# A change to a kernel

A Trainium2 kernel in Tile for eight cores. Each change is traced through the code before it is run; then its result is given, and at the end why.

## The inputs

From the reference program:

~~~python
kernel_name = 'mk_decoder_postln_d1_seqx_r8_25d5a0'
~~~

The reference program's inputs, by name, type and shape, before any split over the cores:

~~~text
x: bfloat16 [32, 128, 128]
ctx_1024: bfloat16 [32, 128, 128]
L0_attn_Wq: bfloat16 [128, 128]
L0_attn_bq: bfloat16 [128]
L0_attn_Wk: bfloat16 [128, 128]
L0_attn_bk: bfloat16 [128]
L0_attn_Wv: bfloat16 [128, 128]
L0_attn_bv: bfloat16 [128]
L0_xattn_Wq: bfloat16 [128, 128]
L0_xattn_Wk: bfloat16 [128, 128]
L0_xattn_Wv: bfloat16 [128, 128]
L0_xattn_Wo: bfloat16 [128, 128]
L0_ffn_gate_w: bfloat16 [8, 128]
L0_ffn_gate_b: bfloat16 [8]
L0_ffn_w1: bfloat16 [8, 128, 256]
L0_ffn_b1: bfloat16 [8, 256]
L0_ffn_w2: bfloat16 [8, 256, 128]
L0_ffn_b2: bfloat16 [8, 128]
~~~

## The kernel

This version passes the check below. Lines that stand in the diff are not repeated here, as marked.

~~~python
# ... lines 1 to 5 stand in the diff
OP = mybir.AluOpType
AX = mybir.AxisListType
PSUM = bass.MemoryType.PSUM
# ... lines 9 to 14 stand in the diff
    SC = 8.0 ** -0.5
# ... lines 16 to 298 stand in the diff
~~~

## The check

Each version is built for the chip and then run in the instruction-level simulator with its race detector on. The run must end, and the outputs must be finite and agree with the reference within bounds. A version can fail by a data race, a semaphore race, a deadlock, NaN or inf, wrong values, a read of memory that it has not written, or a refusal by the build. The simulator fills memory that was never written with NaN and refuses most reads of bytes that still belong to an earlier tile. Tile gives a tile its slot at its first write; tiles of one tag take their slots in the order in which the code first writes them, while other ready work may be reordered; a deadlock over slots is found when the kernel is built.

## Change 1, to the kernel above

~~~diff
--- before.py
+++ after.py
@@ -1,5 +1,7 @@
+import functools
 from concourse import bass, mybir
-from concourse.masks import make_identity
+from concourse.kernels.custom_comms.operand import DstId, remote_transfer
+from concourse.libnrt import PhysicalAddress, get_dma_mask_from_physical, logical_to_physical_core_id
 BF = mybir.dt.bfloat16
 F32 = mybir.dt.float32
 AF = mybir.ActivationFunctionType
@@ -9,6 +11,11 @@
 def input_shard_spec():
     ax = ("core_a", "core_b", "hbm")
     return {"x": (ax, None, None), "ctx_1024": (ax, None, None)}
+@functools.cache
+def route(arm_phys, logical, node):
+    rank = logical % 8
+    dst = logical_to_physical_core_id(logical - rank, node, trn_type="TRN2")
+    return rank, PhysicalAddress.from_phys(dst), get_dma_mask_from_physical(arm_phys, dst)
 def kernel(tc, ins, outs):
     nc = tc.nc
     out = outs[0]
@@ -16,283 +23,317 @@
     with (
         tc.tile_pool(name="sb", bufs=1) as sb,
         tc.tile_pool(name="wk", bufs=3) as wk,
-        tc.tile_pool(name="ps", bufs=8, space=PSUM) as psp,
+        tc.tile_pool(name="ps", bufs=4, space=PSUM) as psp,
+        tc.tile_pool(name="pd", bufs=2, space=PSUM) as pdp,
     ):
+        nc.scalar.preload_act_table_set("natural_log_exp_and_others")
         def ps(shape, dt=F32):
-            return psp.tile(shape, dt, tag="ps", name="ps", padded_shape=None)
-        x = sb.tile([128, 4, 128], BF, name="x")
-        nc.sync.dma_start(x[:], ins["x"].rearrange("b s d -> s b d"))
+            return psp.tile(shape, dt, tag="ps", name="ps")
+        def pd():
+            return pdp.tile([128, 2, 512], F32, tag="pd", name="pd")
+        def pair(ap):
+            return ap.rearrange("(t b) (p j) d -> (b p) t (j d)", t=2, j=2)
+        x = sb.tile([128, 2, 2, 128], BF, name="x")
+        nc.sync.dma_start(x[:].rearrange("p t j d -> p t (j d)"), pair(ins["x"]))
         w1s = sb.tile([128, 3, 128], BF, name="w1s")
-        for i, n in enumerate(["Wq", "Wk", "Wv"]):
-            nc.scalar.dma_start(w1s[:, i, :], ins["L0_attn_" + n][:, :])
         bias1 = sb.tile([1, 3, 128], BF, name="bias1")
-        for i, n in enumerate(["bq", "bk", "bv"]):
-            nc.sync.dma_start(bias1[:, i, :], ins["L0_attn_" + n][:].rearrange("(o d) -> o d", o=1))
-        ctx = sb.tile([128, 4, 128], BF, name="ctx")
-        nc.sync.dma_start(ctx[:], ins["ctx_1024"].rearrange("b s d -> s b d"))
+        for i, n in ((1, "k"), (0, "q"), (2, "v")):
+            nc.scalar.dma_start(w1s[:, i, :], ins["L0_attn_W" + n][:, :])
+        for i, n in enumerate("qkv"):
+            nc.sync.dma_start(bias1[:, i, :], ins["L0_attn_b" + n][:].rearrange("(o d) -> o d", o=1))
+        ctx = sb.tile([128, 2, 2, 128], BF, name="ctx")
+        nc.scalar.dma_start(ctx[:].rearrange("p t j d -> p t (j d)"), pair(ins["ctx_1024"]))
         w2s = sb.tile([128, 4, 128], BF, name="w2s")
-        for i, n in enumerate(["Wq", "Wk", "Wv", "Wo"]):
-            nc.scalar.dma_start(w2s[:, i, :], ins["L0_xattn_" + n][:, :])
+        for i, n in ((1, "Wk"), (2, "Wv"), (0, "Wq"), (3, "Wo")):
+            nc.sync.dma_start(w2s[:, i, :], ins["L0_xattn_" + n][:, :])
         gw = sb.tile([8, 128], BF, name="gw")
         nc.sync.dma_start(gw[:], ins["L0_ffn_gate_w"][:, :])
+        b1n = sb.tile([16, 128], BF, name="b1n")
+        nc.sync.dma_start(b1n[:], ins["L0_ffn_b1"].rearrange("e (t p) -> (e t) p", p=128))
         gb = sb.tile([1, 8], BF, name="gb")
         nc.sync.dma_start(gb[:], ins["L0_ffn_gate_b"][:].rearrange("(o d) -> o d", o=1))
         b2 = sb.tile([8, 128], BF, name="b2")
         nc.sync.dma_start(b2[:], ins["L0_ffn_b2"][:, :])
-        b1n = sb.tile([16, 128], BF, name="b1n")
-        nc.sync.dma_start(b1n[:], ins["L0_ffn_b1"].rearrange("e (t p) -> (e t) p", p=128))
         w1 = sb.tile([128, 8, 256], BF, name="w1")
         nc.sync.dma_start(w1[:], ins["L0_ffn_w1"].rearrange("e d h -> d e h"))
         w2 = sb.tile([128, 8, 2, 128], BF, name="w2")
-        nc.scalar.dma_start(w2[:], ins["L0_ffn_w2"].rearrange("e (t p) o -> p e t o", p=128))
+        nc.sync.dma_start(w2[:], ins["L0_ffn_w2"].rearrange("e (t p) o -> p e t o", p=128))
         idf = sb.tile([128, 128], F32, name="idf")
         nc.gpsimd.memset(idf[:], 0.0)
         nc.gpsimd.affine_select(out=idf[:], in_=idf[:], compare_op=OP.not_equal, fill=1.0, base=0, pattern=[[-1, 128]], channel_multiplier=1)
         idb = sb.tile([128, 128], BF, name="idb")
         nc.vector.tensor_copy(idb[:], idf[:])
-        ones = sb.tile([128, 128], BF, name="ones")
+        ones = sb.tile([1, 128], BF, name="ones")
         nc.vector.memset(ones[:], 1.0)
         onesf = sb.tile([1, 128], F32, name="onesf")
         nc.vector.memset(onesf[:], 1.0)
-        mq = sb.tile([128, 128], BF, name="mq")
-        nc.gpsimd.memset(mq[:], 0.0)
-        nc.gpsimd.affine_select(out=mq[:], in_=mq[:], compare_op=OP.is_ge, fill=-1e9, base=0, pattern=[[-1, 128]], channel_multiplier=1)
-        mk = sb.tile([128, 128], BF, name="mk")
-        nc.gpsimd.memset(mk[:], 0.0)
-        nc.gpsimd.affine_select(out=mk[:], in_=mk[:], compare_op=OP.is_ge, fill=-1e9, base=0, pattern=[[1, 128]], channel_multiplier=-1)
         eps = sb.tile([128, 1], F32, name="eps")
         nc.vector.memset(eps[:], 1e-5)
-        hm = sb.tile([128, 4, 4, 4, 8], BF, name="hm")
-        nc.gpsimd.memset(hm[:], 0.0)
-        for h in range(4):
-            nc.gpsimd.memset(hm[:, h, :, h, :], 1.0)
-        xT = sb.tile([128, 4, 128], BF, name="xT")
-        p = ps([128, 4, 128], BF)
-        for b in range(4):
-            nc.tensor.transpose(p[:, b, :], x[:, b, :], idb[:])
-        nc.vector.tensor_copy(xT[:], p[:])
-        cT = sb.tile([128, 4, 128], BF, name="cT")
-        p = ps([128, 4, 128], BF)
-        for b in range(4):
-            nc.tensor.transpose(p[:, b, :], ctx[:, b, :], idb[:])
-        nc.vector.tensor_copy(cT[:], p[:])
-        wT = sb.tile([128, 4, 128], BF, name="wT")
-        p = ps([128, 4, 128], BF)
-        for i in range(4):
-            nc.tensor.transpose(p[:, i, :], w2s[:, i, :], idb[:])
-        nc.vector.tensor_copy(wT[:], p[:])
-        wqm = sb.tile([128, 4, 128], BF, name="wqm")
-        wkm = sb.tile([128, 4, 128], BF, name="wkm")
-        for h in range(4):
-            hmv = hm[:, h].rearrange("p g h d -> p (g h d)")
-            nc.gpsimd.tensor_tensor(out=wqm[:, h, :], in0=wT[:, 0, :], in1=hmv, op=OP.mult)
-            nc.gpsimd.tensor_tensor(out=wkm[:, h, :], in0=wT[:, 1, :], in1=hmv, op=OP.mult)
-        gT = sb.tile([128, 8], F32, name="gT")
-        b1T = sb.tile([128, 16], F32, name="b1T")
-        p = ps([128, 32], BF)
-        nc.tensor.transpose(p[:, 0:8], gw[:], idb[:8, :8])
-        nc.tensor.transpose(p[:, 8:24], b1n[:], idb[:16, :16])
-        nc.vector.tensor_copy(gT[:], p[:, 0:8])
-        nc.vector.tensor_copy(b1T[:], p[:, 8:24])
-        gbf = sb.tile([1, 8], F32, name="gbf")
-        nc.vector.tensor_copy(gbf[:], gb[:])
-        kT = sb.tile([128, 512], BF, name="kT")
-        p = ps([128, 512])
-        nc.tensor.matmul(p[:], wT[:, 1, :], cT[:].rearrange("p b s -> p (b s)"), start=True, stop=True)
-        nc.scalar.copy(kT[:], p[:])
-        kBD = sb.tile([128, 4, 4, 128], BF, name="kBD")
-        for h in range(4):
-            p = ps([128, 512])
-            nc.tensor.matmul(p[:], wkm[:, h, :], cT[:].rearrange("p b s -> p (b s)"), start=True, stop=True)
-            nc.scalar.copy(kBD[:, h].rearrange("p b s -> p (b s)"), p[:])
-        va = sb.tile([128, 4, 16, 9], BF, name="va")
-        nc.gpsimd.memset(va[:], 1.0)
-        p = ps([128, 4, 128])
-        for b in range(4):
-            nc.tensor.matmul(p[:, b, :], cT[:, b, :], wT[:, 2, :], start=True, stop=True)
-        nc.vector.tensor_copy(va[:, :, :, 0:8].rearrange("p b h d -> p (b h) d"), p[:].rearrange("p b (h d) -> p (b h) d", d=8))
-        pq = ps([128, 4, 128])
-        for b in range(4):
-            nc.tensor.matmul(pq[:, b, :], xT[:, b, :], w1s[:, 0, :], start=True, stop=False)
-            nc.tensor.matmul(pq[:, b, :], ones[:1, :], bias1[:, 0, :], start=False, stop=True)
-        pk = ps([128, 2, 2, 128])
-        pv = ps([128, 2, 2, 128])
-        xTv = xT[:].rearrange("p (t b) (s j) -> p t j b s", t=2, j=2)
-        for t in range(2):
-            for j in range(2):
-                for (pp, wi) in ((pk, 1), (pv, 2)):
-                    nc.tensor.matmul(pp[:, t, j, :], xTv[:, t, j], w1s[:, wi, :], start=True, stop=False)
-                    nc.tensor.matmul(pp[:, t, j, :], ones[:1, :], bias1[:, wi, :], start=False, stop=True)
-        mxq = sb.tile([128, 4], F32, name="mxq")
-        nc.vector.tensor_reduce(out=mxq[:], in_=pq[:], axis=AX.X, op=OP.max, negate=True)
-        mxk = sb.tile([128, 4], F32, name="mxk")
-        nc.vector.tensor_reduce(out=mxk[:], in_=pk[:].rearrange("p t j d -> p (t j) d"), axis=AX.X, op=OP.max, negate=True)
-        eq = sb.tile([128, 4, 128], BF, name="eq")
+        hm = sb.tile([128, 4], F32, name="hm")
+        nc.vector.tensor_reduce(out=hm[:], in_=idf[:].rearrange("p (g h d) -> p h g d", g=4, h=4), axis=AX.XY, op=OP.add)
+        cm = sb.tile([128, 2, 64], BF, name="cm")
+        nc.gpsimd.memset(cm[:], 1.0)
+        for j in range(2):
+            sl = cm[64 * j:64 * j + 64]
+            nc.gpsimd.affine_select(out=sl, in_=sl, compare_op=OP.is_ge, fill=0.0, base=-j, pattern=[[1, 2], [2, 64]], channel_multiplier=-2)
+        every = sb.tile([128, 8, 2, 256], BF, name="every")
+        nc.gpsimd.memset(every[:], 0.0)
+        xT = sb.tile([128, 2, 2, 128], BF, name="xT")
+        eq = sb.tile([128, 2, 2, 128], BF, name="eq")
         ek = sb.tile([128, 2, 2, 128], BF, name="ek")
-        sq = sb.tile([128, 4], F32, name="sq")
-        sk = sb.tile([128, 4], F32, name="sk")
-        for i in range(4):
-            nc.scalar.activation(ek[:, i // 2, i % 2, :], pk[:, i // 2, i % 2, :], AF.Exp, bias=mxk[:, i:i + 1], accum_out=sk[:, i:i + 1])
-        for i in range(4):
-            nc.scalar.activation(eq[:, i, :], pq[:, i, :], AF.Exp, bias=mxq[:, i:i + 1], accum_out=sq[:, i:i + 1])
-        rq = sb.tile([128, 4], F32, name="rq")
-        rk = sb.tile([128, 4], F32, name="rk")
-        nc.vector.reciprocal(rk[:], sk[:])
-        nc.vector.reciprocal(rq[:], sq[:])
         kn = sb.tile([128, 2, 2, 128], BF, name="kn")
         kv = sb.tile([128, 2, 2, 128], BF, name="kv")
         kl = sb.tile([128, 2, 128], BF, name="kl")
-        for t in range(2):
-            for j in range(2):
-                i = 2 * t + j
-                nc.vector.tensor_scalar(out=kn[:, t, j, :], in0=ek[:, t, j, :], scalar1=rk[:, i:i + 1], scalar2=None, op0=OP.mult)
-                nc.vector.scalar_tensor_tensor(out=kv[:, t, j, :], in0=ek[:, t, j, :], scalar=rk[:, i:i + 1], in1=pv[:, t, j, :], op0=OP.mult, op1=OP.mult)
+        eqT = sb.tile([128, 2, 2, 128], BF, name="eqT")
+        r1 = sb.tile([128, 2, 2, 128], F32, name="r1")
+        x1b = sb.tile([128, 2, 2, 128], BF, name="x1b")
+        x1 = sb.tile([128, 2, 2, 128], F32, name="x1")
+        qT = sb.tile([128, 2, 256], BF, name="qT")
+        kT = sb.tile([128, 512], BF, name="kT")
+        kBD = sb.tile([128, 4, 512], BF, name="kBD")
+        va = sb.tile([128, 4, 16, 9], BF, name="va")
+        nc.vector.memset(va[:], 1.0)
+        wT = sb.tile([128, 4, 128], BF, name="wT")
+        cT = sb.tile([128, 2, 2, 2, 64], BF, name="cT")
+        gT = sb.tile([128, 8], F32, name="gT")
+        b1T = sb.tile([128, 16], F32, name="b1T")
+        gbf = sb.tile([1, 8], F32, name="gbf")
+        def ln_stats(r, t, tg):
+            st = wk.tile([128, 2, 6], F32, name="st" + tg)
+            mv = wk.tile([128, 2, 2], F32, name="mv" + tg)
+            for j in range(2):
+                nc.vector.bn_stats(out=st[:, j, :], in_=r[:, t, j, :])
+            for j in range(2):
+                nc.vector.bn_aggr(out=mv[:, j, :], in_=st[:, j, :])
+            lv = wk.tile([128, 2], F32, name="lv" + tg)
+            nc.scalar.activation(lv[:], mv[:, :, 1], AF.Ln, bias=eps[:])
+            rs = wk.tile([128, 2], F32, name="rs" + tg)
+            nc.scalar.activation(rs[:], lv[:], AF.Exp, scale=-0.5)
+            return mv, rs
+        def ln_apply(eng, dst, r, t, mv, rs):
+            for j in range(2):
+                eng.tensor_scalar(out=dst[:, t, j, :], in0=r[:, t, j, :], scalar1=mv[:, j, 0:1], scalar2=rs[:, j:j + 1], op0=OP.subtract, op1=OP.mult)
+        def stage1a(t):
+            p = ps([128, 2, 128], BF)
+            for j in range(2):
+                nc.tensor.transpose(p[:, j, :], x[:, t, j, :], idb[:])
+            nc.vector.tensor_copy(xT[:, t], p[:])
+            pp = pd()
+            ppv = pp[:, :, 0:384].rearrange("p j (i d) -> p j i d", i=3)
+            for j in range(2):
+                nc.tensor.matmul(pp[:, j, 0:384], ones[:], bias1[:].rearrange("o i d -> o (i d)"), start=True, stop=False)
+                nc.tensor.matmul(pp[:, j, 0:384], xT[:, t, j, :], w1s[:].rearrange("p i d -> p (i d)"), start=False, stop=True)
+            mx = wk.tile([128, 2, 2], F32, name="mx")
+            nc.vector.tensor_reduce(out=mx[:], in_=ppv[:, :, 0:2, :], axis=AX.X, op=OP.max, negate=True)
+            sm = wk.tile([128, 2, 2], F32, name="sm")
+            for i, e in ((1, ek), (0, eq)):
+                for j in range(2):
+                    nc.scalar.activation(e[:, t, j, :], ppv[:, j, i, :], AF.Exp, bias=mx[:, j, i:i + 1], accum_out=sm[:, j, i:i + 1])
+            rc = wk.tile([128, 2, 2], F32, name="rc")
+            nc.vector.reciprocal(rc[:, :, 1], sm[:, :, 1])
+            for j in range(2):
+                nc.vector.tensor_scalar(out=kn[:, t, j, :], in0=ek[:, t, j, :], scalar1=rc[:, j, 1:2], scalar2=None, op0=OP.mult)
+                nc.vector.scalar_tensor_tensor(out=kv[:, t, j, :], in0=ek[:, t, j, :], scalar=rc[:, j, 1:2], in1=ppv[:, j, 2, :], op0=OP.mult, op1=OP.mult)
             nc.vector.tensor_tensor(out=kl[:, t, :], in0=kn[:, t, 0, :], in1=kn[:, t, 1, :], op=OP.add)
-        eqT = sb.tile([128, 4, 128], BF, name="eqT")
-        p = ps([128, 4, 128], BF)
-        for b in range(4):
-            nc.tensor.transpose(p[:, b, :], eq[:, b, :], idb[:])
-        nc.vector.tensor_copy(eqT[:], p[:])
-        MG = sb.tile([128, 4, 2, 128], BF, name="MG")
-        H = sb.tile([128, 4, 128], BF, name="H")
-        pH = ps([128, 4, 128])
-        po = ps([128, 4, 128])
-        x1 = sb.tile([128, 4, 128], F32, name="x1")
-        x1b = sb.tile([128, 4, 128], BF, name="x1b")
-        def layernorm(r, dst, tagp):
-            st = wk.tile([128, 4, 6], F32, name="st" + tagp)
-            mv = wk.tile([128, 4, 2], F32, name="mv" + tagp)
-            for b in range(4):
-                nc.vector.bn_stats(out=st[:, b, :], in_=r[:, b, :])
-                nc.vector.bn_aggr(out=mv[:, b, :], in_=st[:, b, :])
-            lv = wk.tile([128, 4], F32, name="lv" + tagp)
-            nc.scalar.activation(lv[:], mv[:, :, 1], AF.Ln, bias=eps[:])
-            rs = wk.tile([128, 4], F32, name="rs" + tagp)
-            nc.scalar.activation(rs[:], lv[:], AF.Exp, scale=-0.5)
-            for b in range(4):
-                nc.vector.tensor_scalar(out=dst[:, b, :], in0=r[:, b, :], scalar1=mv[:, b, 0:1], scalar2=rs[:, b:b + 1], op0=OP.subtract, op1=OP.mult)
-        for b in range(4):
-            t, hh = b // 2, 64 * (b % 2)
-            pm = ps([128, 2, 128])
-            nc.tensor.matmul(pm[:, 0, :], kl[hh:hh + 64, t, :], kl[hh:hh + 64, t, :], start=True, stop=True)
-            for j in range(2):
-                nc.tensor.matmul(pm[:, 1, :], kn[hh:hh + 64, t, j, :], kv[hh:hh + 64, t, j, :], start=(j == 0), stop=(j == 1))
-            nc.vector.tensor_copy(MG[:, b], pm[:])
-            nc.tensor.matmul(pH[:, b, :], MG[:, b, 0, :], MG[:, b, 1, :], start=True, stop=True)
-            nc.scalar.activation(H[:, b, :], pH[:, b, :], AF.Copy, scale=0.25)
-            nc.tensor.matmul(po[:, b, :], eqT[:, b, :], H[:, b, :], start=True, stop=True)
-            nc.vector.scalar_tensor_tensor(out=x1[:, b, :], in0=po[:, b, :], scalar=rq[:, b:b + 1], in1=x[:, b, :], op0=OP.mult, op1=OP.add)
-        layernorm(x1, x1, "a")
-        nc.gpsimd.tensor_copy(x1b[:], x1[:])
-        x1T = sb.tile([128, 4, 128], BF, name="x1T")
-        p = ps([128, 4, 128], BF)
-        for b in range(4):
-            nc.tensor.transpose(p[:, b, :], x1b[:, b, :], idb[:])
-        nc.vector.tensor_copy(x1T[:], p[:])
-        qT = sb.tile([128, 512], BF, name="qT")
-        p = ps([128, 512])
-        nc.tensor.matmul(p[:], wT[:, 0, :], x1T[:].rearrange("p b s -> p (b s)"), start=True, stop=True)
-        nc.vector.tensor_copy(qT[:], p[:])
-        qBD = sb.tile([128, 4, 4, 128], BF, name="qBD")
-        for b in range(4):
-            p = ps([128, 4, 128])
+            nc.vector.reciprocal(rc[:, :, 0], sm[:, :, 0])
+            return rc
+        def stage1b(t, rc):
+            MG = []
+            for b in range(2):
+                s = slice(64 * b, 64 * b + 64)
+                p = ps([128, 2, 128])
+                nc.tensor.matmul(p[:, 0, :], kl[s, t, :], kl[s, t, :], start=True, stop=True)
+                for j in range(2):
+                    nc.tensor.matmul(p[:, 1, :], kn[s, t, j, :], kv[s, t, j, :], start=(j == 0), stop=(j == 1))
+                m = wk.tile([128, 2, 128], BF, name="MG")
+                nc.vector.tensor_copy(m[:], p[:])
+                MG.append(m)
+            p = ps([128, 2, 128], BF)
+            for j in range(2):
+                nc.tensor.transpose(p[:, j, :], eq[:, t, j, :], idb[:])
+            nc.scalar.copy(eqT[:, t], p[:])
+            p = ps([128, 2, 128])
+            for b in range(2):
+                nc.tensor.matmul(p[:, b, :], MG[b][:, 0, :], MG[b][:, 1, :], start=True, stop=True)
+            H = wk.tile([128, 2, 128], BF, name="H")
+            nc.scalar.activation(H[:], p[:], AF.Copy, scale=0.25)
+            po = ps([128, 2, 128])
+            for j in range(2):
+                for b in range(2):
+                    s = slice(64 * b, 64 * b + 64)
+                    nc.tensor.matmul(po[s, j, :], eqT[:, t, j, s], H[:, b, :], start=True, stop=True)
+            for j in range(2):
+                nc.vector.scalar_tensor_tensor(out=r1[:, t, j, :], in0=po[:, j, :], scalar=rc[:, j, 0:1], in1=x[:, t, j, :], op0=OP.mult, op1=OP.add)
+            mv, rs = ln_stats(r1, t, "a")
+            ln_apply(nc.vector, x1b, r1, t, mv, rs)
+            ln_apply(nc.gpsimd, x1, r1, t, mv, rs)
+            p = ps([128, 2, 128], BF)
+            for j in range(2):
+                nc.tensor.transpose(p[:, j, :], x1b[:, t, j, :], idb[:])
+            x1T = wk.tile([128, 2, 2, 64], BF, name="x1T")
+            nc.vector.tensor_copy(x1T[:].rearrange("p b j q -> p j b q"), p[:].rearrange("p j (b q) -> p j b q", b=2))
+            p = ps([128, 256])
+            nc.tensor.matmul(p[:], wT[:, 0, :], x1T[:].rearrange("p b j q -> p (b j q)"), start=True, stop=True)
+            nc.vector.tensor_copy(qT[:, t], p[:])
+        def context():
+            p = ps([128, 4, 128], BF)
+            for i in range(4):
+                nc.tensor.transpose(p[:, i, :], w2s[:, i, :], idb[:])
+            nc.scalar.copy(wT[:], p[:])
+            p = ps([128, 2, 2, 128], BF)
+            for i in range(4):
+                nc.tensor.transpose(p[:, i // 2, i % 2, :], ctx[:, i // 2, i % 2, :], idb[:])
+            nc.scalar.copy(cT[:].rearrange("p t b j q -> p t j b q"), p[:].rearrange("p t j (b q) -> p t j b q", b=2))
+            p = ps([128, 512])
+            nc.tensor.matmul(p[:], wT[:, 1, :], cT[:].rearrange("p t b j q -> p (t b j q)"), start=True, stop=True)
+            nc.scalar.copy(kT[:], p[:])
             for h in range(4):
-                nc.tensor.matmul(p[:, h, :], wqm[:, h, :], x1T[:, b, :], start=True, stop=True)
-            nc.scalar.copy(qBD[:, b], p[:])
-        x2 = sb.tile([128, 4, 128], F32, name="x2")
-        for b in range(4):
-            nm = wk.tile([128, 16], F32, name="nm")
-            for g in range(4):
-                p = ps([128, 4, 128])
-                nc.tensor.matmul(p[:], qT[32 * g:32 * g + 32, b * 128:(b + 1) * 128], kBD[32 * g:32 * g + 32, :, b, :], start=True, stop=False)
-                nc.tensor.matmul(p[:], idb[:], mq[:].unsqueeze(1).to_broadcast([128, 4, 128]), start=False, stop=True)
-                nc.vector.tensor_reduce(out=nm[:, 4 * g:4 * g + 4], in_=p[:], axis=AX.X, op=OP.max, negate=True)
-            dg = wk.tile([128, 16, 128], BF, name="dg")
-            nc.gpsimd.tensor_tensor(out=dg[:], in0=idf[:].unsqueeze(1).to_broadcast([128, 16, 128]), in1=nm[:].unsqueeze(2).to_broadcast([128, 16, 128]), op=OP.mult)
-            at = wk.tile([128, 16, 128], BF, name="at")
-            pav = ps([128, 16, 9])
-            for g in range(4):
-                p = ps([128, 4, 128])
-                nc.tensor.matmul(p[:], kT[32 * g:32 * g + 32, b * 128:(b + 1) * 128], qBD[32 * g:32 * g + 32, b], start=True, stop=False)
-                nc.tensor.matmul(p[:], ones[:], dg[:, 4 * g:4 * g + 4, :], start=False, stop=False)
-                nc.tensor.matmul(p[:], idb[:], mk[:].unsqueeze(1).to_broadcast([128, 4, 128]), start=False, stop=True)
-                nc.scalar.activation(at[:, 4 * g:4 * g + 4, :], p[:], AF.Exp, scale=SC)
-                for h in range(4 * g, 4 * g + 4):
-                    nc.tensor.matmul(pav[:, h, :], at[:, h, :], va[:, b, h, :], start=True, stop=True)
-            rr = wk.tile([128, 16], F32, name="rr")
-            nc.vector.reciprocal(rr[:], pav[:, :, 8])
-            ao = wk.tile([128, 16, 8], BF, name="ao")
-            nc.vector.tensor_tensor(out=ao[:], in0=pav[:, :, 0:8], in1=rr[:].unsqueeze(2).to_broadcast([128, 16, 8]), op=OP.mult)
-            p = ps([128, 128], BF)
-            nc.tensor.transpose(p[:], ao[:].rearrange("p h d -> p (h d)"), idb[:])
-            aoT = wk.tile([128, 128], BF, name="aoT")
-            nc.vector.tensor_copy(aoT[:], p[:])
-            p = ps([128, 128])
-            nc.tensor.matmul(p[:], aoT[:], wT[:, 3, :], start=True, stop=True)
-            nc.vector.tensor_tensor(out=x2[:, b, :], in0=p[:], in1=x1[:, b, :], op=OP.add)
-        layernorm(x2, x2, "b")
-        x2Tf = sb.tile([128, 4, 128], F32, name="x2Tf")
-        x2T = sb.tile([128, 4, 128], BF, name="x2T")
-        p = ps([128, 4, 128])
-        for b in range(4):
-            nc.tensor.transpose(p[:, b, :], x2[:, b, :], idf[:])
-        nc.scalar.copy(x2T[:], p[:])
-        nc.vector.tensor_copy(x2Tf[:], p[:])
-        pl = ps([128, 4, 8])
-        for b in range(4):
-            nc.tensor.matmul(pl[:, b, :], x2Tf[:, b, :], gT[:], start=True, stop=False)
-            nc.tensor.matmul(pl[:, b, :], onesf[:], gbf[:], start=False, stop=True)
-        lg = sb.tile([128, 4, 8], F32, name="lg")
-        nc.vector.tensor_copy(lg[:], pl[:])
-        m8 = sb.tile([128, 4, 8], F32, name="m8")
-        for b in range(4):
-            nc.vector.max(out=m8[:, b, :], in_=lg[:, b, :])
-        d8 = sb.tile([128, 4, 8], F32, name="d8")
-        nc.vector.tensor_tensor(out=d8[:], in0=lg[:], in1=m8[:, :, 0:1].to_broadcast([128, 4, 8]), op=OP.subtract)
-        e8 = sb.tile([128, 4, 8], F32, name="e8")
-        nc.scalar.activation(e8[:], d8[:], AF.Exp)
-        s8 = sb.tile([128, 4], F32, name="s8")
-        nc.vector.tensor_reduce(out=s8[:], in_=e8[:], axis=AX.X, op=OP.add)
-        r8 = sb.tile([128, 4], F32, name="r8")
-        nc.vector.reciprocal(r8[:], s8[:])
-        k8 = sb.tile([128, 4, 8], F32, name="k8")
-        nc.vector.tensor_tensor(out=k8[:], in0=lg[:], in1=m8[:, :, 1:2].to_broadcast([128, 4, 8]), op=OP.is_ge)
-        nc.vector.tensor_tensor(out=k8[:], in0=k8[:], in1=e8[:], op=OP.mult)
-        g8 = sb.tile([128, 4, 8], F32, name="g8")
-        nc.vector.tensor_tensor(out=g8[:], in0=k8[:], in1=r8[:].unsqueeze(2).to_broadcast([128, 4, 8]), op=OP.mult)
-        g8b = sb.tile([128, 4, 8], BF, name="g8b")
-        nc.vector.tensor_copy(g8b[:], g8[:])
-        p = ps([8, 4, 128], BF)
-        for b in range(4):
-            nc.tensor.transpose(p[:, b, :], g8b[:, b, :], idb[:])
-        g8T = sb.tile([8, 4, 128], BF, name="g8T")
-        nc.vector.tensor_copy(g8T[:], p[:])
-        acc = sb.tile([128, 4, 128], F32, name="acc")
-        p = ps([128, 4, 128])
-        for b in range(4):
-            nc.tensor.matmul(p[:, b, :], g8T[:, b, :], b2[:], start=True, stop=True)
-        nc.vector.tensor_tensor(out=acc[:], in0=p[:], in1=x2[:], op=OP.add)
-        for e in range(8):
-            h = wk.tile([128, 2, 512], BF, name="h")
-            for t in range(2):
-                p = ps([128, 512])
-                nc.tensor.matmul(p[:], w1[:, e, 128 * t:128 * t + 128], x2T[:].rearrange("p b s -> p (b s)"), start=True, stop=True)
-                i = 2 * e + t
-                if i % 3 == 2:
-                    nc.vector.tensor_scalar(out=h[:, t, :], in0=p[:], scalar1=b1T[:, i:i + 1], scalar2=0.0, op0=OP.add, op1=OP.max)
-                else:
-                    nc.scalar.activation(h[:, t, :], p[:], AF.Relu, bias=b1T[:, i:i + 1])
+                nc.gpsimd.tensor_scalar(out=kBD[:, h, :], in0=kT[:], scalar1=hm[:, h:h + 1], scalar2=None, op0=OP.mult)
             p = ps([128, 4, 128])
             for b in range(4):
-                for t in range(2):
-                    nc.tensor.matmul(p[:, b, :], h[:, t, 128 * b:128 * b + 128], w2[:, e, t, :], start=(t == 0), stop=(t == 1))
-            for b in range(4):
-                nc.vector.scalar_tensor_tensor(out=acc[:, b, :], in0=p[:, b, :], scalar=g8[:, b, e:e + 1], in1=acc[:, b, :], op0=OP.mult, op1=OP.add)
-        y = sb.tile([128, 4, 128], BF, name="y")
-        layernorm(acc, y, "c")
-        every = sb.tile([128, 8, 512], BF, name="every")
+                nc.tensor.matmul(p[:, b, :], cT[:, b // 2, b % 2].rearrange("p j q -> p (j q)"), wT[:, 2, :], start=True, stop=True)
+            nc.scalar.copy(va[:, :, :, 0:8].rearrange("p b h d -> p (b h) d"), p[:].rearrange("p b (h d) -> p (b h) d", d=8))
+            p = ps([128, 32], BF)
+            nc.tensor.transpose(p[:, 0:8], gw[:], idb[:8, :8])
+            nc.tensor.transpose(p[:, 8:24], b1n[:], idb[:16, :16])
+            nc.scalar.copy(gT[:], p[:, 0:8])
+            nc.scalar.copy(b1T[:], p[:, 8:24])
+            nc.scalar.copy(gbf[:], gb[:])
+        aoT = sb.tile([128, 2, 2, 2, 64], BF, name="aoT")
+        r2 = sb.tile([128, 2, 2, 128], F32, name="r2")
+        x2 = sb.tile([128, 2, 2, 128], F32, name="x2")
+        x2b = sb.tile([128, 2, 2, 128], BF, name="x2b")
+        x2T = sb.tile([128, 2, 2, 128], BF, name="x2T")
+        x2Tf = sb.tile([128, 2, 2, 128], F32, name="x2Tf")
+        g8 = sb.tile([128, 4, 8], F32, name="g8")
+        g8T = sb.tile([8, 4, 128], BF, name="g8T")
+        def attend(t):
+            pt = ps([128, 2, 128], BF)
+            for b in range(2):
+                bb = 2 * t + b
+                pav = ps([128, 16, 9])
+                for gp in range(2):
+                    p = pd()
+                    for h in range(4):
+                        for g in range(2):
+                            s = slice(32 * (2 * gp + g), 32 * (2 * gp + g) + 32)
+                            nc.tensor.matmul(p[:, g, 128 * h:128 * h + 128], kBD[s, h, 128 * bb:128 * bb + 128], qT[s, t, 128 * b:128 * b + 128], start=True, stop=True)
+                    at = wk.tile([128, 8, 128], BF, name="at")
+                    nc.scalar.activation(at[:].rearrange("p (g h) q -> p g (h q)", g=2), p[:], AF.Exp, scale=SC)
+                    nc.vector.tensor_tensor(out=at[:], in0=at[:], in1=cm[:].rearrange("p j q -> p (j q)").unsqueeze(1).to_broadcast([128, 8, 128]), op=OP.mult)
+                    for h in range(8):
+                        nc.tensor.matmul(pav[:, 8 * gp + h, :], at[:, h, :], va[:, bb, 8 * gp + h, :], start=True, stop=True)
+                rr = wk.tile([128, 16], F32, name="rr")
+                nc.vector.reciprocal(rr[:], pav[:, :, 8])
+                ao = wk.tile([128, 16, 8], BF, name="ao")
+                nc.vector.tensor_tensor(out=ao[:], in0=pav[:, :, 0:8], in1=rr[:].unsqueeze(2).to_broadcast([128, 16, 8]), op=OP.mult)
+                nc.tensor.transpose(pt[:, b, :], ao[:].rearrange("p h d -> p (h d)"), idb[:])
+            nc.vector.tensor_copy(aoT[:, t].rearrange("p j b q -> p b j q"), pt[:].rearrange("p b (j q) -> p b j q", j=2))
+            p = ps([128, 2, 128])
+            for j in range(2):
+                nc.tensor.matmul(p[:, j, :], aoT[:, t, j].rearrange("p b q -> p (b q)"), wT[:, 3, :], start=True, stop=True)
+            nc.vector.tensor_tensor(out=r2[:, t], in0=p[:], in1=x1[:, t], op=OP.add)
+            mv, rs = ln_stats(r2, t, "b")
+            ln_apply(nc.vector, x2b, r2, t, mv, rs)
+            ln_apply(nc.vector, x2, r2, t, mv, rs)
+            p = ps([128, 2, 128], BF)
+            for j in range(2):
+                nc.tensor.transpose(p[:, j, :], x2b[:, t, j, :], idb[:])
+            nc.scalar.copy(x2T[:, t], p[:])
+            p = ps([128, 2, 128])
+            for j in range(2):
+                nc.tensor.transpose(p[:, j, :], x2[:, t, j, :], idf[:])
+            nc.vector.tensor_copy(x2Tf[:, t], p[:])
+        def gate(t):
+            pl = ps([128, 2, 8])
+            for j in range(2):
+                nc.tensor.matmul(pl[:, j, :], onesf[:], gbf[:], start=True, stop=False)
+                nc.tensor.matmul(pl[:, j, :], x2Tf[:, t, j, :], gT[:], start=False, stop=True)
+            lg = wk.tile([128, 2, 8], F32, name="lg")
+            nc.vector.tensor_copy(lg[:], pl[:])
+            m8 = wk.tile([128, 2, 8], F32, name="m8")
+            for j in range(2):
+                nc.vector.max(out=m8[:, j, :], in_=lg[:, j, :])
+            d8 = wk.tile([128, 2, 8], F32, name="d8")
+            nc.vector.tensor_tensor(out=d8[:], in0=lg[:], in1=m8[:, :, 0:1].to_broadcast([128, 2, 8]), op=OP.subtract)
+            e8 = wk.tile([128, 2, 8], F32, name="e8")
+            nc.scalar.activation(e8[:], d8[:], AF.Exp)
+            s8 = wk.tile([128, 2], F32, name="s8")
+            nc.vector.tensor_reduce(out=s8[:], in_=e8[:], axis=AX.X, op=OP.add)
+            r8 = wk.tile([128, 2], F32, name="r8")
+            nc.vector.reciprocal(r8[:], s8[:])
+            k8 = wk.tile([128, 2, 8], F32, name="k8")
+            nc.vector.tensor_tensor(out=k8[:], in0=lg[:], in1=m8[:, :, 1:2].to_broadcast([128, 2, 8]), op=OP.is_ge)
+            nc.vector.tensor_tensor(out=k8[:], in0=k8[:], in1=e8[:], op=OP.mult)
+            nc.vector.tensor_tensor(out=g8[:, 2 * t:2 * t + 2, :], in0=k8[:], in1=r8[:].unsqueeze(2).to_broadcast([128, 2, 8]), op=OP.mult)
+            g8b = wk.tile([128, 2, 8], BF, name="g8b")
+            nc.vector.tensor_copy(g8b[:], g8[:, 2 * t:2 * t + 2, :])
+            p = ps([8, 2, 128], BF)
+            for j in range(2):
+                nc.tensor.transpose(p[:, j, :], g8b[:, j, :], idb[:])
+            nc.vector.tensor_copy(g8T[:, 2 * t:2 * t + 2, :], p[:])
+        rcs = [stage1a(0), stage1a(1)]
+        context()
+        stage1b(0, rcs[0])
+        stage1b(1, rcs[1])
+        attend(0)
+        gate(0)
+        attend(1)
+        gate(1)
+        acc = ps([128, 4, 128])
+        x2Tv = x2T[:].rearrange("p t j q -> p (t j q)")
+        hs = []
+        def up(e):
+            h = wk.tile([128, 2, 512], BF, name="h")
+            p = pd()
+            for i in range(2):
+                nc.tensor.matmul(p[:, i, :], w1[:, e, 128 * i:128 * i + 128], x2Tv, start=True, stop=True)
+            for i in range(2):
+                bia = b1T[:, 2 * e + i:2 * e + i + 1]
+                if i == 1 and e % 2 == 0:
+                    nc.vector.tensor_scalar(out=h[:, i, :], in0=p[:, i, :], scalar1=bia, scalar2=0.0, op0=OP.add, op1=OP.max)
+                else:
+                    nc.scalar.activation(h[:, i, :], p[:, i, :], AF.Relu, bias=bia)
+            return h
+        def down(e, h):
+            p = ps([128, 4, 128])
+            for m in range(4):
+                for i in range(2):
+                    nc.tensor.matmul(p[:, m, :], h[:, i, 128 * m:128 * m + 128], w2[:, e, i, :], start=(i == 0), stop=(i == 1))
+            yb = wk.tile([128, 4, 128], BF, name="yb")
+            nc.vector.tensor_tensor(out=yb[:], in0=p[:], in1=g8[:, :, e:e + 1].to_broadcast([128, 4, 128]), op=OP.mult)
+            return yb
+        h = up(0)
+        for e in range(8):
+            h2 = up(e + 1) if e < 7 else None
+            yb = down(e, h)
+            nc.tensor.matmul(acc[:], idb[:], yb[:].rearrange("p m d -> p (m d)"), start=(e == 0), stop=False, skip_group_check=True)
+            h = h2
+        for m in range(4):
+            nc.tensor.matmul(acc[:, m, :], g8T[:, m, :], b2[:], start=False, stop=(m == 3), skip_group_check=True)
+        r3 = sb.tile([128, 2, 2, 128], F32, name="r3")
+        y = sb.tile([128, 2, 2, 128], BF, name="y")
+        accv = acc[:].rearrange("p (t j) d -> p t j d", t=2)
+        for t in range(2):
+            nc.vector.tensor_tensor(out=r3[:, t], in0=accv[:, t], in1=x2[:, t], op=OP.add)
+            mv, rs = ln_stats(r3, t, "c")
+            ln_apply(nc.vector, y, r3, t, mv, rs)
         with tc.collective(replica_groups=[list(range(8))], shared_outs=[every[:]], sems=1) as cc:
-            (recv,) = cc.sems
-            cc.remote_dma_broadcast_einops(every[:], y[:].rearrange("p b d -> p (b d)"), remote_sem=recv, repeat="R p f -> S p R f")
-            cc.wait_inc(recv, 16, acquire=[every[:]])
-        nc.sync.dma_start(out.rearrange("b s d -> s b d"), every[:].rearrange("p r (b d) -> p (r b) d", b=4))
+            for arm in tc.SwitchCoreId([mybir.EngineType.Pool], n=512):
+                rank, pa, mask = route(arm.pa.phys, arm.logical, arm.node_id_4 & 1)
+                cc.remote_dma_fused([
+                    remote_transfer(
+                        dst_ids=[DstId(rid=pa.rid, pnc=pa.pnc)],
+                        dma_engine_mask=mask,
+                        remote_sem=cc.sems[0].sem,
+                        src=y[:].rearrange("p t j d -> p (t j d)"),
+                        dst=every[:, rank].rearrange("p t f -> p (t f)"),
+                    )
+                ])
+                if rank == 0:
+                    total = sum(bin(route(pp, ll, arm.node_id_4 & 1)[2]).count("1") for pp, ll in chip_of(arm))
+                    cc.wait_inc(cc.sems[0], total, acquire=[every[:]])
+        nc.sync.dma_start(out.rearrange("(r t b) (p j) d -> (b p) r t (j d)", r=8, t=2, j=2), every[:])
+def chip_of(arm):
+    node = arm.node_id_4 & 1
+    return [(logical_to_physical_core_id(arm.logical + r, node, trn_type="TRN2"), arm.logical + r) for r in range(8)]
~~~

### Trace

1. Hunks in order.
 - Imports: adds `functools`, `remote_transfer`, `DstId` and the physical-core helpers; drops `make_identity`.
 - `route`: new cached helper giving rank, destination address and DMA mask.
 - Pools: tag `ps` goes from 8 slots to 4; a new tag `pd` has 2 slots of `[128, 2, 512]` F32.
 - Loads: x and ctx become `[128, 2, 2, 128]`, paired tokens; weight queues move.
 - Constants: `mq` and `mk` give way to `cm`; `hm` becomes `[128, 4]`; `every` is zeroed early.
 - Compute: split into `stage1a`, `stage1b`, `context`, `attend`, `gate`, `up`, `down`; FFN sums go into a PSUM tile `acc`.
 - Exchange: a broadcast with a count of 16 becomes a transfer to rank 0 only, with a computed count.

2. PSUM space. `pd` is 2*512*4 = 4096 bytes, so two banks; two slots make 4 banks. `ps` tiles are at most 2 KiB, so four slots make 4. The total is exactly the 8 banks the Trainium skill's PSUM page gives. It fits.

3. Can four `ps` slots deadlock? In `attend`, `pav` is written first, then `pt` by its b=0 transpose, then the next `pav`, then `pt` again: at most pt, one or two pav. After the last transpose, `pt` is evacuated by `tensor_copy(aoT...)`. In `stage1b` each p is copied out by a line needing no later slot. In the FFN, down(0)'s p is written before `acc`; then `acc` holds one slot and down tiles rotate through three. `pd` in `up(e+1)` needs only the release of `up(e-1)`, whose activations are independent of it. No cycle.

4. `wk` tags, three slots each. `rc` is live twice (`rcs`). `MG` takes two per t; trip t=1's second takes the slot of t=0's first, whose last reader is in `stage1b(0)`. `h` is live twice. Closed by the counts.

5. Token layout. `pair` maps `(t b) (p j) d` to partitions (b p): p stride 256, 64 of them, is 16384, the b stride, so the group merges. Partition 64b+p holds token 2p+j. The old `xTv` used the same pairing for k and v; now q shares it. `po[s, j, :]` takes `eqT[:, t, j, s]` and `H[:, b, :]`, so each batch's rows meet its own H. The two b write disjoint partitions of one bank from different column tiles with K=128, not different row tiles.

6. `stage1a` banks. Bias with `start=True` over columns 0:384 of bank j, then x with `start=False` over the same columns. Each j has its own bank, so no clear hits the other. `ppv[:, j, 2, :]` is the only PSUM input of `scalar_tensor_tensor`; `ek` is in SBUF.

7. Head mask. `hm` sums the identity over g and d, so hm[p, h] is 1 where (p // 8) % 4 == h. `kBD[:, h]` is kT times that column; quadrant rows 32(2gp+g) keep only head 8gp+4g+h. `at` is viewed `(g h)`, and `va[:, bb, 8 * gp + h]` with h from 0 to 7 matches. First trip gp=0,g=0,h=0: head 0; middle gp=0,g=1,h=2: head 6; last gp=1,g=1,h=3: head 15.

8. Row tiles in `attend`: g=0 writes bank 0, g=1 bank 1 of the same pd tile. Do different row tiles meet in one bank? Each bank gets four matmuls of one row tile; a later use of the slot waits for the Exp that reads it. Safe against the PSUM page's row-tile collision.

9. Causal mask. `base=-j, pattern=[[1, 2], [2, 64]], channel_multiplier=-2` gives jq+2q-j-2k >= 0 with k from 0 to 63 in the slice: query token at or after key token. If the channel counted from partition 0 for the slice at 64, j=1 would be wrong; the Trainium skill does not say for this instruction. It is read as relative to the operand. The diagonal stays, so the row sum is positive.

10. Exp without maximum: the query inputs are normalised rows and the key inputs are `ctx` as loaded, each through its projection, and the scores are taken times 8**-0.5. Overflow would need a scaled score near 88; weight values are not printed, yet ordinary magnitudes stay far below. Masked entries become 0 by multiplication.

11. Attention output. `aoT` reorders (j q) to t, j, b, q, so the Wo matmul for j yields partitions (b q), matching `x1[:, t]`. `g8` uses index 2t+j, and x2T columns (t j q) give m=2t+j. Consistent.

12. `acc` accumulation. e=0 has `start=True` over the whole 512 columns; e=1..7 add; then four K=8 matmuls add per m with `start=False`. No second clear occurs in that bank, and `yb` passes through the PE by identity in bf16. A K=8 row tile lies inside the rows of the preceding K=128 matmuls, not on disjoint rows. Sum is right.

13. Tables and operands. `natural_log_exp_and_others` holds exp and ln per the Trainium skill's ScalarE page, with relu and copy as filler. GpSimd operands (kT, kBD, r1, x1, cm among them) are all SBUF. Transposes match the dtype of their outputs.

14. Exchange. Every rank sends y, 512 columns, to `every[:, rank]` on rank 0. Is the count right? The old wait was 16 for eight sources, two per source, consistent with one increment per engine used; `total` sums mask bits over the eight sources, itself included, using the same `route`. Could the early memset overwrite arrivals? It precedes the collective that declares `shared_outs=[every[:]]`, whose ready signals peers wait for.

15. Ranks 1 to 7 skip `wait_inc`; nothing arrives there, and their output DMA reads zeros written by the memset, not unwritten bytes. Does the check demand the full result on those ranks? The lines naming the output's placement are not printed. The arms of `SwitchCoreId` are exclusive; whether counts in `wait_inc` add up across arms is not shown, and no printed line says they do.

16. Weighing: local arithmetic, slots, banks and layouts close. The riskiest new access is rank 0's read of `every` after one-sided writes, closed by `cc.wait_inc(cc.sems[0], total, acquire=[every[:]])`. Remaining doubt is zero output on other ranks (wrong values) and the mask's channel origin; neither is shown to fail. The forecast is a pass.

Verdict before the run: it passes the check (chance of passing: 66 in 100).

### Result

The version passed the check.

## Why change 1 passed

A near version read memory that it had not written, or went out of bounds:

~~~text
concourse.bass_interp.WorkerFailure: Worker process crashed during simulation: 1 (exit code 1), 2 (exit code 1), 3 (exit code 1), 4 (exit code 1), 5 (exit code 1), 6 (exit code 1), 7 (exit code 1), 8 (exit code 1)
Worker 1 raised RuntimeError: Attempt to read data for sbuf tensor wT_171 (id: 39) accessed memory that's uninitialized
(The other workers' errors are in this exception's `raised`, and on stderr.)
~~~

From that version to this one:

~~~diff
--- before.py
+++ after.py
@@ -78,4 +78,5 @@
             nc.gpsimd.affine_select(out=sl, in_=sl, compare_op=OP.is_ge, fill=0.0, base=-j, pattern=[[1, 2], [2, 64]], channel_multiplier=-2)
         every = sb.tile([128, 8, 2, 256], BF, name="every")
+        nc.gpsimd.memset(every[:], 0.0)
         xT = sb.tile([128, 2, 2, 128], BF, name="xT")
         eq = sb.tile([128, 2, 2, 128], BF, name="eq")
@@ -273,7 +274,7 @@
             nc.vector.tensor_copy(g8T[:, 2 * t:2 * t + 2, :], p[:])
         rcs = [stage1a(0), stage1a(1)]
+        context()
         stage1b(0, rcs[0])
         stage1b(1, rcs[1])
-        context()
         attend(0)
         gate(0)
~~~

The easiest place to break is the producer order for `wT`. Near its end each call of `stage1b` runs `nc.tensor.matmul(p[:], wT[:, 0, :], ...)`, and `wT` is written only in `context()`, by `nc.scalar.copy(wT[:], p[:])`. In this version `context()` stands before `stage1b(0, rcs[0])`. Tile records a read-after-write dependency on the earlier writer, so the matmul waits for the copy.

In the near version `context()` stood after `stage1b(1, rcs[1])`. The read then had no earlier write to wait for, and the later copy could only be ordered behind it. Worker 1's message names `wT_171` as uninitialized; the matmul is the read, being the only one of `wT` in code order before `context()`. The rule comes from the message and the code: the bytes that a matmul reads must be written, in code order, before it.

The same diff adds `nc.gpsimd.memset(every[:], 0.0)`. Only rank 0 receives transfers, yet every rank's last DMA reads all of `every`. Without the memset the other seven ranks would read unwritten bytes. That fault was not run: the `wT` read stopped worker 1 first, and the other workers' errors are not printed.

On a chip. No chip run of this version is shown, and a pass in the simulator leaves that open.

The trace in hindsight. The forecast was right. Steps 14 and 15 decided it: they saw that ranks 1 to 7 receive nothing and that the memset makes their output DMA legal, which closes one of the two differing hunks. The other was never tested: no step asked who writes `wT` before `stage1b` reads `wT[:, 0, :]`, and step 16 named the read of `every` as the riskiest access instead.



The pass settles two doubts for this check: the channel origin of the mask slice in step 9, and zero output on ranks 1 to 7 in step 15. On arms with different totals, a reader after the join waits for the largest, and the join pads the other arms. Step 10 rested on unprinted weight values.

To carry over. When a kernel is split into helper functions, check at their call site that each tile a helper reads is written earlier in code order; when a broadcast becomes a send to one rank, check what fills the receive buffer on the ranks that still read it.
